# A change to a kernel

A Trainium2 kernel in raw Bass. Each change is traced through the code before it is run; then its result is given, and at the end why.

## The inputs

The reference program's inputs, by name, type and shape:

~~~text
x: float32 [32, 64, 1024]
cond_128: float32 [32, 128]
L0_cond_W0: float32 [128, 128]
L0_cond_b0: float32 [128]
L0_cond_W1: float32 [128, 128]
L0_cond_b1: float32 [128]
L0_cond_W2: float32 [128, 8]
L0_cond_b2: float32 [8]
L0_cond_weight: float32 [8, 64, 64, 1]
L0_cond_bias_k: float32 [8, 64]
L0_ffn_W_base: float32 [1024, 1024]
L0_ffn_gate_W: float32 [8, 1024]
L0_ffn_A: float32 [8, 8, 1024]
L0_ffn_B: float32 [8, 1024, 8]
~~~

## The kernel

This version passes the check below. Parts that the changes do not touch are left out, as marked.

~~~python
import concourse.bass as bass
from concourse import mybir
from contextlib import ExitStack
F32 = mybir.dt.float32
F32R = mybir.dt.float32r
U32 = mybir.dt.uint32
I32 = mybir.dt.int32
ACT = mybir.ActivationFunctionType
ALU = mybir.AluOpType
AX = mybir.AxisListType
P = 128
BATCH, CH, D = 32, 64, 1024
TOK = BATCH * CH
TILES = TOK // P
PAIRS = TILES // 2
KC = D // P
HALF = D // 2
HC = KC // 2
K = 8
E, R = 8, 8
ER = E * R
SCALING = 2.0
HID = 128
GZ = E + ER
GW = 2 * GZ
OG = P // K // 2
NG = CH // OG
REP = P // K
AGG_BANK = 2
BLK = HC * HALF
PIECE = BLK // 2
C_EMB, C_W0, C_W1, C_W2 = 0, 32, 160, 288
C_B0, C_B1, C_B2 = 296, 297, 298
C_MLP = 306
C_BK = 306
C_WL = C_BK + CH
C_ALL = C_WL + NG * P
BT = 512
BIAS_PARTS = TOK // BT
B21, B11, B12, B22 = range(4)
W_BLOCKS = [(1, 0), (0, 0), (0, 1), (1, 1)]
G_LOW, G_HIGH, G_DIFF = range(3)
SLOT_A12, SLOT_A11, SLOT_A21, SLOT_A22 = 0, 1, 2, 3
SLOT_S1, SLOT_S2, SLOT_S4, SLOT_S3 = 2, 0, 1, 2
GATE_STEPS = 17
UNITS = 2 * TILES
def build(nc, x, wq, gq, bt, small, out):
    x_t = x.rearrange("b c h -> (b c) h").rearrange("(t p) h -> t p h", p=P)
    out_t = out.rearrange("b c h -> (b c) h").rearrange("(t p) h -> t p h", p=P)
    with ExitStack() as ctx:
        def sb(name, shape, dt=F32):
            return ctx.enter_context(nc.sbuf_tensor(name, shape, dt))
        def ps(name):
            return ctx.enter_context(nc.psum_tensor(name, [P, 512], F32))
        def sem(name):
            return ctx.enter_context(nc.semaphore(name))
        arena = sb("arena", [P, 8 * BLK])
        arena_at = nc.lookup_mloc(arena).addr
        def place(name, n, shape, dt=F32, shift=0):
            return nc.alloc_sbuf_tensor_at(name, shape, dt, offset=arena_at + (n * BLK + shift) * 4)
# ... lines 61 to 120 left out
        lora_t = sb("lora_t", [P, 2, P], F32R)
        x_ps, y2_ps, z_ps, w_ps = ps("x_ps"), ps("y2_ps"), ps("z_ps"), ps("w_ps")
        y_ps = [ps(f"y_ps{h}") for h in range(2)]
        g_ps = ps("g_ps")
        t_ps = ps("t_ps")
        agg_ps = [z_ps, x_ps, w_ps, y2_ps]
        mlp_loaded = sem("mlp_loaded")
        par_loaded = sem("par_loaded")
# ... lines 129 to 140 left out
        mlp_g = sem("mlp_g")
        att_step = sem("att_step")
        att_exped = sem("att_exped")
        att_mm = sem("att_mm")
        diag_ready = sem("diag_ready")
        bias_in_ready = sem("bias_in_ready")
        bias_mm = sem("bias_mm")
        bias_ready = sem("bias_ready")
        agg_mm = sem("agg_mm")
        agg_ready = sem("agg_ready")
# ... lines 151 to 176 left out
        def first_prod(p):
            return 7 * p + 1
        def first_evac(p):
            return 8 * p - 4
        def first_op(p):
            return 7 * p - 1
        def half(h):
            return slice(h * HALF, (h + 1) * HALF)
        def piece(w, n):
            return w[:, n * PIECE:(n + 1) * PIECE]
        def unit_half(n):
            return 1 - n % 2
# ... lines 189 to 191 left out
            def load_xr(tile, h):
                sp.dma_start(x_raw[:, h, :], x_t[tile][:, half(h)]).then_inc(xr_loaded[h], 16)
            def load_xn(tile, parity):
                for i in range(2):
                    sp.dma_start(x_nat[:, parity, i, :], x_t[tile + i]).then_inc(xn_loaded[parity], 16)
            def store(tile, parity, i, h):
                sp.dma_start(out_t[tile + i][:, half(h)], x_nat[:, parity, i, half(h)]).then_inc(out_stored, 16)
            def load_w(b):
                for n in range(2):
                    at = b * BLK + n * PIECE
                    sp.dma_start(piece(w_raw[b], n), wq[:, at:at + PIECE]).then_inc(w_loaded[2 * b + n], 16)
# ... lines 203 to 233 left out
            def step(p, more=True, first=False):
                parity, t, x_free, base = p % 2, 2 * p, 4 * p, first_evac(p)
                if more:
                    sp.wait_ge(x_lo_ready, x_free + 4)
                    load_xr(t + 2, 0)
                if not first:
                    sp.wait_ge(evac, base - 1)
                    store(t - 2, 1 - parity, 1, 0)
                    sp.wait_ge(evac, base)
                    store(t - 2, 1 - parity, 1, 1)
                if more:
                    sp.wait_ge(x_lo_ready, x_free + 5)
                    load_xr(t + 3, 1)
                    sp.wait_ge(out_stored, 64 * p)
                    load_xn(t + 2, 1 - parity)
                    sp.wait_ge(x_lo_ready, x_free + 6)
                    load_xr(t + 3, 0)
                if more is True:
                    sp.wait_ge(x_lo_ready, x_free + 7)
                    load_xr(t + 4, 1)
                sp.wait_ge(evac, base + 4)
                store(t, parity, 0, 0)
                sp.wait_ge(evac, base + 5)
                store(t, parity, 0, 1)
# ... lines 258 to 288 left out
            def x_low(p, n):
                h = unit_half(n)
                pool.wait_ge(x_hi_ready, 4 * p + n + 1)
                nc.gpsimd.tensor_tensor(x_lo[:, h, :], x_raw[:, h, :], x_hi[:, h, :].bitcast(F32),
                                        ALU.subtract).then_inc(x_lo_ready, 1)
            def difference(dst, a, b):
                for k in range(HC):
                    cols = slice(k * HALF, (k + 1) * HALF)
                    nc.gpsimd.tensor_tensor(dst[:, cols], a[:, cols], b[:, cols], ALU.subtract).then_inc(t_step, 1)
# ... lines 298 to 323 left out
        def _(act):
            def x_high(p, n, first=False):
                h = unit_half(n)
                act.wait_ge(xr_loaded[h], (2 * p + n // 2 + 1) * 16)
                if not first:
                    act.wait_ge(y_mm, 4 * p + n - 1)
                nc.scalar.activation(x_hi[:, h, :], x_raw[:, h, :], ACT.Copy).then_inc(x_hi_ready, 1)
            def w_high(b, n):
                act.wait_ge(w_loaded[2 * b + n], 16)
                nc.scalar.activation(piece(w_hi[b], n), piece(w_raw[b], n), ACT.Copy).then_inc(w_hi_ready, 1)
            def t_high(dst, src):
                for n in range(2):
                    nc.scalar.activation(piece(dst, n), piece(src, n), ACT.Copy).then_inc(t_hi_ready, 1)
            def block_high(p, i, first=False):
                if not first:
                    act.wait_ge(y_mm, 4 * p + 2 * i - 2)
                for s in range(2):
                    rows = slice(CH * s, CH * (s + 1))
                    nc.scalar.activation(blk_hi[rows, i, rows],
                                         agg[rows, bass.ds(2 * p + i, 1), :].rearrange("p t c -> p (t c)"),
                                         ACT.Copy).then_inc(blk_hi_ready, 1)
            def y_high(slot, p, n, free=None):
                if free is not None:
                    act.wait_ge(prod_done, free)
                act.wait_ge(y_ready, 4 * p + n + 1)
                nc.scalar.activation(op_hi[:, slot, :], y32[:, n // 2, unit_half(n), :],
                                     ACT.Copy).then_inc(op_hi_ready, 1)
            def s_high(slot, src, ready, free):
                act.wait_ge(prod_done, free)
                act.wait_ge(s_ready, ready)
                nc.scalar.activation(op_hi[:, slot, :], src, ACT.Copy).then_inc(op_hi_ready, 1)
            def ratio_exp(p):
                for i in range(2):
                    act.wait_ge(gate_step, GATE_STEPS * p + 4 + i)
                    nc.scalar.activation(ratio[:, i, :], top[:, i, 0:1], ACT.Exp, bias=top[:, i, 1:2],
                                         scale=-1.0).then_inc(ratio_ready, 1)
            def lora_copy(p, first=False):
                act.wait_ge(lora_t_mm, p + 1)
                if not first:
                    act.wait_ge(lora_done, 4 * p)
                nc.scalar.activation(lora_t[:, :, :].rearrange("p i c -> p (i c)"), t_ps[:, 0:2 * P],
                                     ACT.Copy).then_inc(lora_t_ready, 1)
            def bias_copy(n, bank):
                act.wait_ge(bias_mm, n + 1)
                nc.scalar.activation(bias[:, n * BT:(n + 1) * BT], bank[:, 0:BT], ACT.Copy).then_inc(bias_ready, 1)
            def step(p, more=True, first=False):
                base = first_prod(p)
                if more:
                    x_high(p + 1, 1)
                    block_high(p + 1, 1)
                y_high(SLOT_A22, p, 2, base)
                s_high(SLOT_S1, s12[:, 0, :], 4 * (p - 1) + 1, base)
                if first:
                    act.wait_ge(t_step, 16)
                    t_high(t2_hi, t2)
                s_high(SLOT_S2, s12[:, 1, :], 4 * (p - 1) + 2, base + 1)
                s_high(SLOT_S4, y32[:, 0, 1, :], 4 * (p - 1) + 4, base + 2)
                if more:
                    x_high(p + 1, 2)
                s_high(SLOT_S3, y32[:, 1, 0, :], 4 * (p - 1) + 3, base + 3)
                ratio_exp(p)
                if more:
                    x_high(p + 1, 3)
                    y_high(SLOT_A12, p + 1, 0, base + 5)
                    if more is True:
                        block_high(p + 2, 0)
                        x_high(p + 2, 0)
                    y_high(SLOT_A11, p + 1, 1, base + 6)
                lora_copy(p)
            nc.scalar.preload_act_table(ACT.Gelu)
            act.wait_ge(mlp_loaded, 16)
            for layer, at in ((0, C_B0), (1, C_B1)):
                act.wait_ge(mlp_mm, layer + 1)
                nc.scalar.activation(act_g[:, layer, :], t_ps[:, BATCH * layer:BATCH * (layer + 1)], ACT.Gelu,
                                     bias=par[:, at:at + 1]).then_inc(mlp_g, 1)
            nc.scalar.preload_act_table(ACT.Exp)
            act.wait_ge(att_step, 1)
            nc.scalar.activation(att_exp[:, :], t_ps[0:BATCH, 64:64 + K], ACT.Exp, bias=att_max[:, 0:1],
                                 accum_out=att_sum[:, 0:1]).then_inc(att_exped, 1)
            x_high(0, 0, first=True)
            x_high(0, 1, first=True)
            act.wait_ge(g_loaded, 16)
            for i in range(2):
                nc.scalar.activation(g_w[:, i, :, 0:GZ], g_raw[:, HC * i:HC * (i + 1), :],
                                     ACT.Copy).then_inc(g_hi_ready, 1)
            for g in range(NG // AGG_BANK):
                act.wait_ge(agg_mm, g + 1)
                n = AGG_BANK * OG
                src = agg_ps[g][:, 0:n * TILES].rearrange("p (o t) -> p t o", o=n)
                nc.scalar.activation(agg[:, :, n * g:n * (g + 1)], src, ACT.Copy).then_inc(agg_ready, 1)
            act.wait_ge(zeros_ready, 2)
            act.wait_ge(agg_ready, NG // AGG_BANK)
            block_high(0, 0, first=True)
            bias_copy(0, g_ps)
            block_high(0, 1, first=True)
            w_high(B21, 0)
            w_high(B21, 1)
            bias_copy(1, w_ps)
            y_high(SLOT_A12, 0, 0)
            y_high(SLOT_A11, 0, 1)
            bias_copy(2, y2_ps)
            bias_copy(3, t_ps)
            w_high(B11, 0)
            w_high(B11, 1)
            x_high(0, 2)
            x_high(0, 3)
            w_high(B12, 0)
            w_high(B12, 1)
            w_high(B22, 0)
            w_high(B22, 1)
            act.wait_ge(g_diff_ready, 1)
            nc.scalar.activation(g_w[:, G_DIFF, :, 0:GZ], g_diff[:, :, :], ACT.Copy).then_inc(g_hi_ready, 1)
            act.wait_ge(consts, 8)
            nc.scalar.activation(ident_r[:, :], ident[:, :], ACT.Copy).then_inc(ident_ready, 1)
            y_high(SLOT_A22, 0, 2)
            y_high(SLOT_A21, 0, 3)
            block_high(1, 0)
            x_high(1, 0)
            act.wait_ge(bt_loaded, 32)
            nc.scalar.activation(b_hi[:, :], b_raw[:, :], ACT.Copy).then_inc(b_hi_ready, 1)
            x_high(1, 1)
            block_high(1, 1)
            act.wait_ge(t_step, 4)
            act.wait_ge(g_lo_ready, 3)
            t_high(t1_hi, t1)
            x_high(1, 2)
            ratio_exp(0)
            act.wait_ge(t_step, 12)
            act.wait_ge(t_lo_ready, 2)
            t_high(t3_hi, t3)
            y_high(SLOT_A12, 1, 0, 4)
            x_high(1, 3)
            y_high(SLOT_A11, 1, 1, 4)
            act.wait_ge(t_step, 16)
            act.wait_ge(prod_done, 7)
            t_high(t4_hi, t4)
            block_high(2, 0)
            x_high(2, 0)
            lora_copy(0, first=True)
            step(1, first=True)
            with act.Fori(2, PAIRS - 2) as p:
                step(p)
            step(PAIRS - 2, more=1)
            step(PAIRS - 1, more=False)
        @block.vector
        def _(dve):
            def w_low(b, n):
                dve.wait_ge(w_hi_ready, 2 * b + n + 1)
                nc.vector.tensor_tensor(piece(w_lo[b], n), piece(w_raw[b], n), piece(w_hi[b], n).bitcast(F32),
                                        ALU.subtract).then_inc(w_lo_ready, 1)
            def t_low(dst, src, high, before):
                for n in range(2):
                    dve.wait_ge(t_hi_ready, before + n + 1)
                    nc.vector.tensor_tensor(piece(dst, n), piece(src, n), piece(high, n).bitcast(F32),
                                            ALU.subtract).then_inc(t_lo_ready, 1)
            def block_low(p, i):
                dve.wait_ge(blk_hi_ready, 4 * p + 2 * i + 2)
                for s in range(2):
                    rows = slice(CH * s, CH * (s + 1))
                    nc.vector.tensor_tensor(blk_lo[rows, i, rows],
                                            agg[rows, bass.ds(2 * p + i, 1), :].rearrange("p t c -> p (t c)"),
                                            blk_hi[rows, i, rows].bitcast(F32),
                                            ALU.subtract).then_inc(blk_lo_ready, 1)
            def y_bias(p, n):
                i, h = n // 2, unit_half(n)
                dve.wait_ge(y_mm, 4 * p + n + 1)
                cols = bass.ds((2 * p + i) * P, P)
                nc.vector.tensor_tensor(y32[:, i, h, :].rearrange("p (k c) -> p k c", c=P),
                                        y_ps[h][:, :].rearrange("p (k c) -> p k c", c=P),
                                        bias[:, None, cols].to_broadcast([P, HC, P]),
                                        ALU.add).then_inc(y_ready, 1)
            def op_low(slot, src, ready):
                dve.wait_ge(op_hi_ready, ready)
                nc.vector.tensor_tensor(op_lo[:, slot, :], src, op_hi[:, slot, :].bitcast(F32),
                                        ALU.subtract).then_inc(op_lo_ready, 1)
            def y_low(slot, n, ready):
                op_low(slot, y32[:, n // 2, unit_half(n), :], ready)
            def add_to(parity, i, h, bank):
                cols = x_nat[:, parity, i, half(h)]
                nc.vector.tensor_tensor(cols, bank[:, :], cols, ALU.add).then_inc(evac, 1)
            def gating(p, first=False):
                base = GATE_STEPS * p
                g_v = g_ps[:, 0:2 * GW].rearrange("p (i c) -> p i c", i=2)
                nc.vector.tensor_copy(zg[:, :, :], g_v[:, :, GZ:GW]).then_inc(gate_step, 1)
                dve.wait_ge(gate_step, base + 1)
                nc.vector.tensor_tensor(zg[:, :, 0:E], zg[:, :, 0:E], g_v[:, :, 0:E], ALU.add).then_inc(gate_step, 1)
                dve.wait_ge(gate_step, base + 2)
                nc.vector.tensor_tensor(zg[:, 0, E:GZ], zg[:, 0, E:GZ], g_v[:, 0, E:GZ],
                                        ALU.add).then_inc(gate_step, 1)
                for i in range(2):
                    nc.vector.max(top[:, i, :], zg[:, i, 0:E]).then_inc(gate_step, 1)
                dve.wait_ge(gate_step, base + 5)
                nc.vector.tensor_tensor(zg[:, 1, E:GZ], zg[:, 1, E:GZ], g_v[:, 1, E:GZ],
                                        ALU.add).then_inc(gate_step, 1)
                for i in range(2):
                    nc.vector.max_index(top_at[:, i, :], top[:, i, :], zg[:, i, 0:E]).then_inc(gate_step, 1)
                dve.wait_ge(ratio_ready, 2 * (p + 1))
                nc.vector.tensor_scalar(denom[:, :, :], ratio[:, :, :], 1.0, 1.0 / SCALING,
                                        ALU.add, ALU.mult).then_inc(gate_step, 1)
                dve.wait_ge(gate_step, base + 8)
                nc.vector.tensor_tensor(onehot[:, :, :, :], expert_no[:, None, None, :].to_broadcast([P, 2, 2, E]),
                                        top_at[:, :, 0:2, None].to_broadcast([P, 2, 2, E]),
                                        ALU.is_equal).then_inc(gate_step, 1)
                dve.wait_ge(gate_step, base + 9)
                nc.vector.reciprocal(weight[:, :, 0:1], denom[:, :, :]).then_inc(gate_step, 1)
                dve.wait_ge(gate_step, base + 11)
                nc.vector.tensor_tensor(weight[:, :, 1:2], weight[:, :, 0:1], ratio[:, :, :],
                                        ALU.mult).then_inc(gate_step, 1)
                dve.wait_ge(gate_step, base + 12)
                nc.vector.tensor_tensor(gate2[:, :, :, :], onehot[:, :, :, :],
                                        weight[:, :, :, None].to_broadcast([P, 2, 2, E]),
                                        ALU.mult).then_inc(gate_step, 1)
                dve.wait_ge(gate_step, base + 13)
                nc.vector.tensor_tensor(gate[:, :, :], gate2[:, :, 0, :], gate2[:, :, 1, :],
                                        ALU.add).then_inc(gate_step, 1)
                dve.wait_ge(gate_step, base + 14)
# ... lines 540 to 547 left out
                dve.wait_ge(gate_step, base + 16)
                nc.vector.tensor_tensor(lora_split[:, :, 1, :], lora[:, :, :], lora_split[:, :, 0, :].bitcast(F32),
                                        ALU.subtract).then_inc(gate_step, 1)
            def step(p, parity, j, more=True, first=False):
                prod, ev, op, s = first_prod(p), first_evac(p), first_op(p), 4 * (p - 1)
                if not first:
                    dve.wait_ge(prod_done, prod)
                    dve.wait_ge(evac, ev - 2)
                    add_to(1 - parity, 1, 0, x_ps)
                y_bias(p, 2)
                y_bias(p, 3)
                if not first:
                    dve.wait_ge(lora_done, 4 * p)
                    add_to(1 - parity, 1, 1, x_ps)
                dve.wait_ge(y_ready, 4 * p + 4)
                nc.vector.tensor_tensor(s12[:, 0, :], y32[:, 1, 0, :], y32[:, 1, 1, :], ALU.add).then_inc(s_ready, 1)
                y_low(SLOT_A22, 2, op + 1)
                dve.wait_ge(s_ready, s + 1)
                nc.vector.tensor_tensor(s12[:, 1, :], s12[:, 0, :], y32[:, 0, 0, :],
                                        ALU.subtract).then_inc(s_ready, 1)
                op_low(SLOT_S1, s12[:, 0, :], op + 2)
                nc.vector.tensor_tensor(y32[:, 1, 0, :], y32[:, 0, 0, :], y32[:, 1, 0, :],
                                        ALU.subtract).then_inc(s_ready, 1)
                dve.wait_ge(s_ready, s + 2)
                nc.vector.tensor_tensor(y32[:, 0, 1, :], y32[:, 0, 1, :], s12[:, 1, :],
                                        ALU.subtract).then_inc(s_ready, 1)
                if more:
                    block_low(p + 1, 1)
                op_low(SLOT_S2, s12[:, 1, :], op + 3)
                dve.wait_ge(prod_done, prod + 2)
                dve.wait_ge(xn_loaded[parity], 32 * (j + 1))
                add_to(parity, 0, 0, x_ps)
                op_low(SLOT_S4, y32[:, 0, 1, :], op + 4)
                if first:
                    t_low(t2_lo, t2, t2_hi, 6)
                dve.wait_ge(prod_done, prod + 3)
                add_to(parity, 1, 1, y2_ps)
                op_low(SLOT_S3, y32[:, 1, 0, :], op + 5)
                if more:
                    dve.wait_ge(op_lo_ready, op + 4)
                    y_bias(p + 1, 0)
                dve.wait_ge(prod_done, prod + 4)
                gating(p)
                if more:
                    y_bias(p + 1, 1)
                dve.wait_ge(prod_done, prod + 5)
                add_to(parity, 0, 1, x_ps)
                if more:
                    y_low(SLOT_A12, 0, op + 6)
                    if more is True:
                        block_low(p + 2, 0)
                    y_low(SLOT_A11, 1, op + 7)
                dve.wait_ge(lora_done, 4 * p + 1)
                dve.wait_ge(evac, ev + 1)
                add_to(parity, 0, 0, z_ps)
                dve.wait_ge(lora_done, 4 * p + 2)
                dve.wait_ge(evac, ev + 3)
                add_to(parity, 0, 1, y2_ps)
                dve.wait_ge(lora_done, 4 * p + 3)
                add_to(parity, 1, 0, w_ps)
            dve.wait_ge(mlp_mm, 3)
            nc.vector.tensor_reduce(att_max[:, 0:1], t_ps[0:BATCH, 64:64 + K], AX.X, ALU.max,
                                    negate=True).then_inc(att_step, 1)
            dve.wait_ge(att_exped, 1)
            nc.vector.reciprocal(att_inv[:, :], att_sum[:, :]).then_inc(att_step, 1)
            dve.wait_ge(att_step, 2)
            nc.vector.tensor_scalar(att_rep[:, :, :], att_exp[:, None, :].to_broadcast([BATCH, REP, K]),
                                    att_inv[:, 0:1], None, ALU.mult).then_inc(att_step, 1)
            dve.wait_ge(att_mm, 1)
            nc.vector.tensor_copy(att_t[:, :], t_ps[:, 96:96 + BATCH]).then_inc(att_step, 1)
            dve.wait_ge(att_step, 4)
            dve.wait_ge(consts, 7)
            for s in range(2):
                rows = slice(CH * s, CH * (s + 1))
                att_s = att_t[rows, :].rearrange("p (t s) -> p t s", s=2)[:, :, s]
                nc.vector.tensor_tensor(att_diag[rows, :, :],
                                        group_mask[rows, OG * s:OG * (s + 1), None].to_broadcast([CH, OG, TILES]),
                                        att_s[:, None, :].to_broadcast([CH, OG, TILES]),
                                        ALU.mult).then_inc(diag_ready, 1)
            def bias_product(n):
                per = BATCH // BIAS_PARTS
                if n >= 2:
                    dve.wait_ge(bias_mm, n - 1)
                nc.vector.tensor_tensor(bias_in[:, n % 2, :].rearrange("k (b c) -> k b c", c=CH),
                                        att_t[0:K, n * per:(n + 1) * per, None].to_broadcast([K, per, CH]),
                                        par[0:K, None, C_BK:C_BK + CH].to_broadcast([K, per, CH]),
                                        ALU.mult).then_inc(bias_in_ready, 1)
            dve.wait_ge(par_loaded, 16)
            bias_product(0)
            bias_product(1)
            dve.wait_ge(g_hi_ready, 2)
            for i in range(2):
                nc.vector.tensor_tensor(g_w[:, i, :, GZ:GW], g_raw[:, HC * i:HC * (i + 1), :],
                                        g_w[:, i, :, 0:GZ].bitcast(F32), ALU.subtract).then_inc(g_lo_ready, 1)
            block_low(0, 0)
            block_low(0, 1)
            bias_product(2)
            bias_product(3)
            dve.wait_ge(bias_ready, 1)
            w_low(B21, 0)
            y_bias(0, 0)
            y_low(SLOT_A12, 0, 1)
            y_bias(0, 1)
            w_low(B21, 1)
            y_low(SLOT_A11, 1, 2)
            for n in range(2):
                w_low(B11, n)
            nc.vector.tensor_tensor(g_diff[:, :, :], g_raw[:, HC:KC, :], g_raw[:, 0:HC, :],
                                    ALU.subtract).then_inc(g_diff_ready, 1)
            for b in (B12, B22):
                for n in range(2):
                    w_low(b, n)
            y_bias(0, 2)
            y_low(SLOT_A22, 2, 3)
            y_bias(0, 3)
            y_low(SLOT_A21, 3, 4)
            dve.wait_ge(g_hi_ready, 3)
            nc.vector.tensor_tensor(g_w[:, G_DIFF, :, GZ:GW], g_diff[:, :, :], g_w[:, G_DIFF, :, 0:GZ].bitcast(F32),
                                    ALU.subtract).then_inc(g_lo_ready, 1)
            block_low(1, 0)
            dve.wait_ge(b_hi_ready, 1)
            nc.vector.tensor_tensor(b_lo[:, :], b_raw[:, :], b_hi[:, :].bitcast(F32),
                                    ALU.subtract).then_inc(b_lo_ready, 1)
            block_low(1, 1)
            t_low(t1_lo, t1, t1_hi, 0)
            dve.wait_ge(bias_ready, BIAS_PARTS)
            y_bias(1, 0)
            dve.wait_ge(expert_ready, 1)
            dve.wait_ge(prod_done, 6)
            gating(0, first=True)
            y_bias(1, 1)
            t_low(t3_lo, t3, t3_hi, 2)
            y_low(SLOT_A12, 0, 5)
            y_low(SLOT_A11, 1, 6)
            t_low(t4_lo, t4, t4_hi, 4)
            block_low(2, 0)
            dve.wait_ge(xn_loaded[0], 32)
            for n, (i, h, bank) in enumerate(((0, 0, z_ps), (0, 1, x_ps), (1, 0, w_ps), (1, 1, y2_ps))):
                dve.wait_ge(lora_done, n + 1)
                add_to(0, i, h, bank)
            step(1, 1, 0, first=True)
            with dve.Fori(1, PAIRS // 2 - 1) as j:
                step(2 * j, 0, j)
                step(2 * j + 1, 1, j)
            step(PAIRS - 2, 0, PAIRS // 2 - 1, more=1)
            step(PAIRS - 1, 1, PAIRS // 2 - 1, more=False)
            dve.wait_ge(prod_done, first_prod(PAIRS))
            dve.wait_ge(evac, first_evac(PAIRS) - 2)
            add_to(1, 1, 0, x_ps)
            dve.wait_ge(lora_done, 4 * PAIRS)
            add_to(1, 1, 1, x_ps)
        @block.tensor
        def _(pe):
            def gate_small(i, g, slot, k, low, start=False):
                cols = slice(k * P, (k + 1) * P)
                if low:
                    nc.tensor.matmul(g_ps[:, i * GW:i * GW + GZ], op_lo[:, slot, cols], g_w[:, g, k, 0:GZ],
                                     start=False, stop=False, skip_group_check=True)
                else:
                    nc.tensor.matmul(g_ps[:, i * GW:(i + 1) * GW], op_hi[:, slot, cols], g_w[:, g, k, :],
                                     start=start, stop=False, skip_group_check=True)
            def y_small(p, at):
                n, c, which = at // 12, at % 12 // 3, at % 3
                i, h = n // 2, unit_half(n)
                cols = slice(c * P, (c + 1) * P)
                if at % 12 == 0:
                    pe.wait_ge(x_lo_ready, 4 * p + n + 1)
                    if n % 2 == 0:
                        pe.wait_ge(blk_lo_ready, 4 * p + 2 * i + 2)
                    if not (isinstance(p, int) and 4 * p + n < 2):
                        pe.wait_ge(y_ready, 4 * p + n - 1)
                src = x_lo if which == 2 else x_hi
                by = blk_lo if which == 1 else blk_hi
                mm = nc.tensor.matmul(y_ps[h][:, cols], src[:, h, cols], by[:, i, :], start=(which == 0),
                                      stop=(which == 2), skip_group_check=True)
                if at % 12 == 11:
                    mm.then_inc(y_mm, 1)
            def product(dst, slot, high, low, start, between, by_piece=None):
                for k in range(HC):
                    cols = slice(k * P, (k + 1) * P)
                    w = slice(k * HALF, (k + 1) * HALF)
                    if by_piece is not None and k % 2 == 0:
                        pe.wait_ge(w_lo_ready, by_piece + k // 2 + 1)
                    nc.tensor.matmul(dst[:, :], op_hi[:, slot, cols], high[:, w], start=(start and k == 0),
                                     stop=False, skip_group_check=True)
                    between(3 * k)
                    nc.tensor.matmul(dst[:, :], op_hi[:, slot, cols], low[:, w], start=False, stop=False,
                                     skip_group_check=True)
                    between(3 * k + 1)
                    mm = nc.tensor.matmul(dst[:, :], op_lo[:, slot, cols], high[:, w], start=False, stop=False,
                                          skip_group_check=True)
                    if k == HC - 1:
                        mm.then_inc(prod_done, 1)
                    between(3 * k + 2)
            def lora_half(i, h, bank, between):
                nc.tensor.matmul(bank[:, :], lora_t[:, i, :], b_hi[:, half(h)], start=False, stop=False,
                                 skip_group_check=True)
                between(0)
                nc.tensor.matmul(bank[:, :], lora_t[:, i, :], b_lo[:, half(h)], start=False, stop=False,
                                 skip_group_check=True).then_inc(lora_done, 1)
                between(1)
            def transpose_lora(p, i):
                if i == 0:
                    pe.wait_ge(gate_step, GATE_STEPS * (p + 1))
                    if not isinstance(p, int):
                        pe.wait_ge(lora_t_ready, p)
                    elif p > 0:
                        pe.wait_ge(lora_t_ready, p)
                mm = nc.tensor.matmul(t_ps[:, i * P:(i + 1) * P],
                                      lora_split[:, i, :, :].rearrange("p a c -> p (a c)"), ident_r[:, :],
                                      start=True, stop=True, skip_group_check=True)
                if i == 1:
                    mm.then_inc(lora_t_mm, 1)
            def none(at):
                pass
            def step(p, more=True, first=False):
                prod, ev, op = first_prod(p), first_evac(p), first_op(p)
                def gates_and_y(i, g, slot, y_from, start):
                    def between(at):
                        k, r = at // 3, at % 3
                        if r < 2:
                            gate_small(i, g, slot, k, low=(r == 1), start=(start and at == 0))
                        elif more:
                            y_small(p + 1, y_from + k)
                    return between
                def only_y(y_from):
                    def between(at):
                        if more:
                            y_small(p + 1, y_from + at)
                    return between
                between_a12 = gates_and_y(0, G_HIGH, SLOT_A12, 0, True)
                pe.wait_ge(op_lo_ready, op - 1)
                pe.wait_ge(gate_step, GATE_STEPS * (p - 1) + 6)
                pe.wait_ge(evac, 1 if first else ev - 4)
                def between_p2(at):
                    between_a12(at)
                    if at == 5 and not first:
                        pe.wait_ge(evac, ev - 1)
                        lora_half(1, 1, x_ps, none)
                product(z_ps, SLOT_A12, w_hi[B21], w_lo[B21], True, between_p2)
                pe.wait_ge(op_lo_ready, op)
                pe.wait_ge(evac, ev)
                product(x_ps, SLOT_A11, w_hi[B11], w_lo[B11], True,
                        gates_and_y(0, G_LOW, SLOT_A11, 4, False))
                pe.wait_ge(op_lo_ready, op + 2)
                if first:
                    pe.wait_ge(t_lo_ready, 2)
                product(y2_ps, SLOT_S1, t1_hi, t1_lo, True, gates_and_y(1, G_LOW, SLOT_S1, 8, True))
                if first:
                    pe.wait_ge(t_lo_ready, 6)
                    pe.wait_ge(g_lo_ready, 3)
                product(w_ps, SLOT_A22, t4_hi, t4_lo, True, gates_and_y(1, G_DIFF, SLOT_A22, 12, False))
                pe.wait_ge(op_lo_ready, op + 3)
                pe.wait_ge(evac, ev + 1)
                if first:
                    pe.wait_ge(t_lo_ready, 8)
                product(x_ps, SLOT_S2, t2_hi, t2_lo, False, only_y(16))
                pe.wait_ge(op_lo_ready, op + 4)
                pe.wait_ge(evac, ev + 2)
                def between_p3(at):
                    if at < 10:
                        only_y(28)(at)
                    else:
                        transpose_lora(p, at - 10)
                product(y2_ps, SLOT_S4, w_hi[B22], w_lo[B22], False, between_p3)
                pe.wait_ge(op_lo_ready, op + 5)
                pe.wait_ge(evac, ev + 3)
                def between_p7(at):
                    if at < 10:
                        only_y(38)(at)
                    if at == 4:
                        pe.wait_ge(lora_t_ready, p + 1)
                        lora_half(0, 0, z_ps, none)
                    if at == 6:
                        lora_half(0, 1, y2_ps, none)
                    if at == 8:
                        lora_half(1, 0, w_ps, none)
                product(x_ps, SLOT_S3, t3_hi, t3_lo, False, between_p7)
            def warm(n):
                for _ in range(n):
                    nc.tensor.matmul(y_ps[0][:, :], ones_r[:, :], ones_r[:, None, :].to_broadcast([P, 4, P]),
                                     start=True, stop=True)
            def bias_group(n, bank):
                pe.wait_ge(bias_in_ready, n + 1)
                nc.tensor.matmul(bank[:, 0:BT], ones[:, :], bias_in[:, n % 2, :],
                                 start=True, stop=True).then_inc(bias_mm, 1)
            pe.wait_ge(ones_ready, 1)
            warm(5)
            pe.wait_ge(mlp_loaded, 16)
            nc.tensor.matmul(t_ps[:, 0:BATCH], par[:, C_W0:C_W0 + HID], par[:, C_EMB:C_EMB + BATCH],
                             start=True, stop=True).then_inc(mlp_mm, 1)
            warm(1)
            pe.wait_ge(mlp_g, 1)
            nc.tensor.matmul(t_ps[:, BATCH:2 * BATCH], par[:, C_W1:C_W1 + HID], act_g[:, 0, :],
                             start=True, stop=True).then_inc(mlp_mm, 1)
            warm(2)
            pe.wait_ge(mlp_g, 2)
            pe.wait_ge(consts, 1)
            nc.tensor.matmul(t_ps[0:BATCH, 64:64 + K], act_g[:, 1, :], par[:, C_W2:C_W2 + K],
                             start=True, stop=False)
            nc.tensor.matmul(t_ps[0:BATCH, 64:64 + K], ones[0:1, 0:BATCH], par[0:1, C_B2:C_B2 + K],
                             start=False, stop=True).then_inc(mlp_mm, 1)
            warm(2)
            pe.wait_ge(att_step, 3)
            pe.wait_ge(consts, 5)
            nc.tensor.matmul(t_ps[:, 96:96 + BATCH], att_rep[:, :, :].rearrange("b o k -> b (o k)"),
                             ident32[:, :], start=True, stop=True).then_inc(att_mm, 1)
            warm(2)
            pe.wait_ge(par_loaded, 16)
            pe.wait_ge(diag_ready, 2)
            for g in range(NG):
                bank = agg_ps[g // AGG_BANK]
                at = g % AGG_BANK * OG * TILES
                mm = nc.tensor.matmul(bank[:, at:at + OG * TILES], par[:, C_WL + P * g:C_WL + P * (g + 1)],
                                      att_diag[:, :, :].rearrange("p o t -> p (o t)"), start=True, stop=True)
                if g % AGG_BANK == AGG_BANK - 1:
                    mm.then_inc(agg_mm, 1)
            bias_group(0, g_ps)
            warm(2)
            for at in range(24):
                y_small(0, at)
            pe.wait_ge(agg_ready, NG // AGG_BANK)
            bias_group(1, w_ps)
            bias_group(2, y2_ps)
            pe.wait_ge(att_step, 4)
            bias_group(3, t_ps)
            pe.wait_ge(op_lo_ready, 1)
            pe.wait_ge(g_lo_ready, 2)
            pe.wait_ge(bias_ready, 1)
            def between_q0(at):
                if at % 3 < 2:
                    gate_small(0, G_HIGH, SLOT_A12, at // 3, low=(at % 3 == 1), start=(at == 0))
                else:
                    y_small(0, 24 + at // 3)
            def between_q1(at):
                if at % 3 < 2:
                    gate_small(0, G_LOW, SLOT_A11, at // 3, low=(at % 3 == 1))
                else:
                    y_small(0, 28 + at // 3)
            def between_q3(at):
                if at < 4:
                    y_small(0, 44 + at)
                else:
                    y_small(1, at - 4)
            def between_q4(at):
                if at % 3 < 2:
                    gate_small(1, G_LOW, SLOT_A21, at // 3, low=(at % 3 == 1), start=(at == 0))
                else:
                    y_small(1, 8 + at // 3)
            def between_q5(at):
                if at % 3 < 2:
                    gate_small(1, G_HIGH, SLOT_A22, at // 3, low=(at % 3 == 1))
                else:
                    y_small(1, 12 + at // 3)
            def between_q7(at):
                if at < 10:
                    y_small(1, 28 + at)
                else:
                    transpose_lora(0, at - 10)
            product(z_ps, SLOT_A12, w_hi[B21], w_lo[B21], True, between_q0, by_piece=0)
            pe.wait_ge(op_lo_ready, 2)
            product(z_ps, SLOT_A11, w_hi[B11], w_lo[B11], False, between_q1, by_piece=2)
            product(x_ps, SLOT_A11, w_hi[B12], w_lo[B12], True, lambda at: y_small(0, 32 + at), by_piece=4)
            product(x_ps, SLOT_A12, w_hi[B22], w_lo[B22], False, between_q3, by_piece=6)
            pe.wait_ge(op_lo_ready, 4)
            pe.wait_ge(bias_ready, 4)
            product(w_ps, SLOT_A21, w_hi[B11], w_lo[B11], True, between_q4)
            product(w_ps, SLOT_A22, w_hi[B21], w_lo[B21], False, between_q5)
            product(y2_ps, SLOT_A21, w_hi[B12], w_lo[B12], True, lambda at: y_small(1, 16 + at))
            pe.wait_ge(ident_ready, 1)
            product(y2_ps, SLOT_A22, w_hi[B22], w_lo[B22], False, between_q7)
            pe.wait_ge(lora_t_ready, 1)
            pe.wait_ge(b_lo_ready, 1)
            for n, (i, h, bank) in enumerate(((0, 0, z_ps), (0, 1, x_ps), (1, 0, w_ps), (1, 1, y2_ps))):
                lora_half(i, h, bank, lambda at: y_small(1, 38 + 2 * n + at))
            y_small(1, 46)
            y_small(1, 47)
            step(1, first=True)
            with pe.Fori(2, PAIRS - 2) as p:
                step(p)
            step(PAIRS - 2)
            step(PAIRS - 1, more=False)
            pe.wait_ge(evac, first_evac(PAIRS) - 1)
            lora_half(1, 1, x_ps, none)
def kernel(**inputs):
    import numpy as np
    import concourse.bacc as bacc
    from concourse import mybir as mb
    from concourse.bass_utils import run_bass_kernel_spmd
    a = {k: np.asarray(v) for k, v in inputs.items()}
    wt = a["L0_ffn_W_base"].T.reshape(2, HC, P, 2, HALF).transpose(2, 0, 3, 1, 4).reshape(P, 2, 2, BLK)
    wq = np.stack([wt[:, i, j] for i, j in W_BLOCKS], axis=1).reshape(P, 4 * BLK)
    gq = np.concatenate([a["L0_ffn_gate_W"], a["L0_ffn_A"].reshape(ER, D)], axis=0).T
    gq = gq.reshape(KC, P, GZ).transpose(1, 0, 2).reshape(P, KC * GZ)
    bt = a["L0_ffn_B"].transpose(0, 2, 1).reshape(ER, D)
    small = np.zeros((P, C_ALL), np.float32)
    small[:, C_EMB:C_EMB + BATCH] = a["cond_128"].T
    small[:, C_W0:C_W0 + HID] = a["L0_cond_W0"]
    small[:, C_W1:C_W1 + HID] = a["L0_cond_W1"]
    small[:, C_W2:C_W2 + K] = a["L0_cond_W2"]
    small[:, C_B0] = a["L0_cond_b0"]
    small[:, C_B1] = a["L0_cond_b1"]
    small[0, C_B2:C_B2 + K] = a["L0_cond_b2"]
    small[0:K, C_BK:C_BK + CH] = a["L0_cond_bias_k"]
    wl = a["L0_cond_weight"].reshape(K, NG, OG, CH).transpose(2, 0, 1, 3).reshape(CH, NG, CH)
    for s in range(2):
        view = small[CH * s:CH * (s + 1), C_WL:C_ALL]
        for g in range(NG):
            view[:, P * g + CH * s:P * g + CH * (s + 1)] = wl[:, g]
    nc = bacc.Bacc("TRN2", target_bir_lowering=False, num_devices=1)
    arrays = {"x_in": a["x"], "wq_in": wq, "gq_in": gq, "bt_in": bt, "small_in": small}
    arrays = {k: np.ascontiguousarray(v) for k, v in arrays.items()}
    aps = [nc.dram_tensor(k, v.shape, mb.dt.from_np(v.dtype), kind="ExternalInput").ap() for k, v in arrays.items()]
    out = nc.dram_tensor("out_0", (BATCH, CH, D), mb.dt.float32, kind="ExternalOutput").ap()
    build(nc, *aps, out)
    r = run_bass_kernel_spmd(nc, [arrays], core_ids=[0])
    return r.results[0]["out_0"]
~~~

## The check

Each version is built for the chip and then run in the instruction-level simulator with its race detector on. The run must end, and the outputs must be finite and agree with the reference within bounds. A version can fail by a data race, a semaphore race, a deadlock, NaN or inf, wrong values, a read of memory that it has not written, or a refusal by the build. The simulator fills memory that was never written with NaN and refuses most reads of bytes that still belong to an earlier tile.

## Change 1, to the kernel above

~~~diff
--- before.py
+++ after.py
@@ -418,11 +418,8 @@
             block_high(0, 1, first=True)
             w_high(B21, 0)
             w_high(B21, 1)
-            bias_copy(1, w_ps)
             y_high(SLOT_A12, 0, 0)
             y_high(SLOT_A11, 0, 1)
-            bias_copy(2, y2_ps)
-            bias_copy(3, t_ps)
             w_high(B11, 0)
             w_high(B11, 1)
             x_high(0, 2)
@@ -431,12 +428,15 @@
             w_high(B12, 1)
             w_high(B22, 0)
             w_high(B22, 1)
+            bias_copy(1, w_ps)
             act.wait_ge(g_diff_ready, 1)
             nc.scalar.activation(g_w[:, G_DIFF, :, 0:GZ], g_diff[:, :, :], ACT.Copy).then_inc(g_hi_ready, 1)
             act.wait_ge(consts, 8)
             nc.scalar.activation(ident_r[:, :], ident[:, :], ACT.Copy).then_inc(ident_ready, 1)
+            bias_copy(2, y2_ps)
             y_high(SLOT_A22, 0, 2)
             y_high(SLOT_A21, 0, 3)
+            bias_copy(3, t_ps)
             block_high(1, 0)
             x_high(1, 0)
             act.wait_ge(bt_loaded, 32)
@@ -642,7 +642,6 @@
             block_low(0, 0)
             block_low(0, 1)
             bias_product(2)
-            bias_product(3)
             dve.wait_ge(bias_ready, 1)
             w_low(B21, 0)
             y_bias(0, 0)
@@ -657,6 +656,7 @@
             for b in (B12, B22):
                 for n in range(2):
                     w_low(b, n)
+            bias_product(3)
             y_bias(0, 2)
             y_low(SLOT_A22, 2, 3)
             y_bias(0, 3)
@@ -670,7 +670,6 @@
                                     ALU.subtract).then_inc(b_lo_ready, 1)
             block_low(1, 1)
             t_low(t1_lo, t1, t1_hi, 0)
-            dve.wait_ge(bias_ready, BIAS_PARTS)
             y_bias(1, 0)
             dve.wait_ge(expert_ready, 1)
             dve.wait_ge(prod_done, 6)
@@ -685,6 +684,7 @@
             for n, (i, h, bank) in enumerate(((0, 0, z_ps), (0, 1, x_ps), (1, 0, w_ps), (1, 1, y2_ps))):
                 dve.wait_ge(lora_done, n + 1)
                 add_to(0, i, h, bank)
+            dve.wait_ge(bias_ready, BIAS_PARTS)
             step(1, 1, 0, first=True)
             with dve.Fori(1, PAIRS // 2 - 1) as j:
                 step(2 * j, 0, j)
@@ -867,10 +867,6 @@
             for at in range(24):
                 y_small(0, at)
             pe.wait_ge(agg_ready, NG // AGG_BANK)
-            bias_group(1, w_ps)
-            bias_group(2, y2_ps)
-            pe.wait_ge(att_step, 4)
-            bias_group(3, t_ps)
             pe.wait_ge(op_lo_ready, 1)
             pe.wait_ge(g_lo_ready, 2)
             pe.wait_ge(bias_ready, 1)
@@ -907,14 +903,20 @@
             product(z_ps, SLOT_A12, w_hi[B21], w_lo[B21], True, between_q0, by_piece=0)
             pe.wait_ge(op_lo_ready, 2)
             product(z_ps, SLOT_A11, w_hi[B11], w_lo[B11], False, between_q1, by_piece=2)
+            bias_group(1, w_ps)
             product(x_ps, SLOT_A11, w_hi[B12], w_lo[B12], True, lambda at: y_small(0, 32 + at), by_piece=4)
+            bias_group(2, y2_ps)
             product(x_ps, SLOT_A12, w_hi[B22], w_lo[B22], False, between_q3, by_piece=6)
+            pe.wait_ge(att_step, 4)
+            bias_group(3, t_ps)
             pe.wait_ge(op_lo_ready, 4)
-            pe.wait_ge(bias_ready, 4)
+            pe.wait_ge(bias_ready, 2)
             product(w_ps, SLOT_A21, w_hi[B11], w_lo[B11], True, between_q4)
             product(w_ps, SLOT_A22, w_hi[B21], w_lo[B21], False, between_q5)
+            pe.wait_ge(bias_ready, 3)
             product(y2_ps, SLOT_A21, w_hi[B12], w_lo[B12], True, lambda at: y_small(1, 16 + at))
             pe.wait_ge(ident_ready, 1)
+            pe.wait_ge(bias_ready, 4)
             product(y2_ps, SLOT_A22, w_hi[B22], w_lo[B22], False, between_q7)
             pe.wait_ge(lora_t_ready, 1)
             pe.wait_ge(b_lo_ready, 1)
~~~

### Trace

1. Hunks in order.
 - ACT, first hunk: `bias_copy(1, w_ps)`, `bias_copy(2, y2_ps)` and `bias_copy(3, t_ps)` leave their early places (wait `bias_mm`, write `bias`, increment `bias_ready`).
 - ACT, second hunk: copy 1 goes after `w_high(B22, 1)`, copy 2 after `ident_r`, copy 3 after `y_high(SLOT_A21, 0, 3)` and before `block_high(1, 0)`.
 - DVE: `bias_product(3)` moves behind the `w_low` loop (buffer `bias_in[:, 1]`); the wait `bias_ready >= BIAS_PARTS` moves from before `y_bias(1, 0)` to before `step(1, ...)`.
 - PE: `bias_group(1..3)` move between the first products, group 3 with its `att_step` wait after the fourth; the `bias_ready` wait of 4 splits into 2, 3 and 4.

2. Bias columns: BT = 512 and P = 128, so each part covers four tiles, or two pairs. `y_bias(1, n)` reads columns from (2+i)*128 up to 512, all in part 0. DVE still has `dve.wait_ge(bias_ready, 1)` before `y_bias(0, 0)`. The first reader of part 1 is `y_bias(2, 0)` inside `step(1)`, behind the moved wait of 4. The early release is covered.

3. Does `bias_in` get overwritten too soon? `bias_product(2)` waits `bias_mm >= 1`, and `bias_product(3)` waits `bias_mm >= 2`, set by `bias_group(1)`, the reader of slot 1. Group 3 waits `bias_in_ready >= 4`. These orders hold.

4. PSUM banks. Groups 1 and 2 reuse `w_ps` and `y2_ps`, which ACT read for `agg`; `pe.wait_ge(agg_ready, NG // AGG_BANK)` remains earlier on PE. The first product into `w_ps` waits `bias_ready >= 2`, the first into `y2_ps` waits 3, and the transpose into `t_ps` in `between_q7` follows the wait of 4. `att_step >= 4` guards group 3 against the copy out of `t_ps`. No bank conflict appears.

5. Can PE reach `bias_group(1)`? Product q0 needs `w_lo_ready` 1 and 2 and, in `y_small(0, 24)`, `x_lo_ready >= 3`, `blk_lo_ready >= 4` and `y_ready >= 1`. q1 needs `w_lo_ready` 3 and 4 and `op_lo_ready` 2. ACT issues `w_high(B21)`, `y_high` for slots A12 and A11, `w_high(B11)` and `x_high(0, 2)` before any moved copy. The DVE counterparts come before `bias_product(3)`. Group 1 runs, `bias_mm` becomes 2, and ACT copy 1 and DVE `bias_product(3)` pass.

6. q2 needs `w_lo_ready` 5 and 6 and `x_lo_ready >= 4` at `y_small(0, 36)`. ACT's `x_high(0, 3)` and `w_high(B12)` precede copy 1. Group 2 waits `bias_in_ready >= 3`, met by `bias_product(2)`; `bias_mm` becomes 3.

7. q3 is `product(x_ps, SLOT_A12, ..., between_q3, by_piece=6)`. At at = 0..3 it issues `y_small(0, 44..47)`, making `y_mm` 4. At at = 4 it calls `y_small(1, 0)`: p = 1, n = 0, so PE waits `x_lo_ready >= 5`, then `blk_lo_ready >= 6` and `y_ready >= 3`. This is in the middle of q3, before the moved `bias_group(3, t_ps)`.

8. Who supplies those values? `x_low(1, 0)` on the pool waits `x_hi_ready >= 5`. ACT's increments are `x_high(0, 0)`, `(0, 1)`, `(0, 2)`, `(0, 3)`, then `x_high(1, 0)` as the fifth. Likewise `block_low(1, 0)` waits `blk_hi_ready >= 6`; blocks (0,0) and (0,1) give 4, so `block_high(1, 0)` is required. Both now sit behind `bias_copy(3, t_ps)`.

9. What does copy 3 need? `act.wait_ge(bias_mm, n + 1)` with n = 3 is `bias_mm >= 4`. Only four groups increment it, and the fourth follows q3 on PE. Could another ACT point pass it? No: the Trainium skill's PSUM page makes the ScalarE queue strict FIFO, and the wait stands ahead of both producers in ACT's stream.

10. The cycle closes: PE in q3 waits for `x_lo_ready` 5; the pool waits for `x_hi_ready` 5; ACT waits for `bias_mm` 4; PE issues that group only after q3. DVE stalls as well, at `block_low(1, 0)`. Pool's call order is partly left out, but `x_low`'s printed wait suffices, and the `blk_lo_ready` branch is wholly printed.

11. Weighing: steps 2 to 4 close the buffer and bank questions, with no race before the stall. The circular wait depends on program order and holds on every schedule. The forecast is a deadlock during the fourth prologue product.

Verdict before the run: it deadlocks (chance of passing: 2 in 100).

### Result

The version deadlocked.

~~~text
DeadlockException: Deadlock detected!
simulate(): machine quiescent with 17 timeline(s) still parked — deadlock:
  core 0 I-101: parked on SemWait { wait: SyncWait { sync_type: semaphore, id: 142, ant_name: Some("b_lo_ready"), wait_mode: sem_ge_imm, wait_value: Some(1), wait_reg: None }, receive_overhead_ns: 0 }
  core 0 I-1674: parked on SemWait { wait: SyncWait { sync_type: semaphore, id: 144, ant_name: Some("x_lo_ready"), wait_mode: sem_ge_imm, wait_value: Some(5), wait_reg: None }, receive_overhead_ns: 12 }
  core 0 I-276: parked on SemWait { wait: SyncWait { sync_type: semaphore, id: 143, ant_name: Some("x_hi_ready"), wait_mode: sem_ge_imm, wait_value: Some(5), wait_reg: None }, receive_overhead_ns: 35 }
  core 0 I-400: parked on SemWait { wait: SyncWait { sync_type: semaphore, id: 129, ant_name: Some("bias_mm"), wait_mode: sem_ge_imm, wait_value: Some(4), wait_reg: None }, receive_overhead_ns: 8 }
  core 0 I-774: parked on SemWait { wait: SyncWait { sync_type: semaphore, id: 145, ant_name: Some("blk_hi_ready"), wait_mode: sem_ge_imm, wait_value: Some(6), wait_reg: None }, receive_overhead_ns: 7 }
[cut]
~~~

## Trying a fix

Steps 7 to 10 found it: I-1674 (`x_lo_ready` 5), I-276 (`x_hi_ready` 5), I-400 (`bias_mm` 4) and I-774 (`blk_hi_ready` 6) are its PE, pool, ACT and DVE waits. Group 3 must precede q3; `bias_product(3)` needs only group 1.

~~~diff
--- before.py
+++ after.py
@@ -907,7 +907,7 @@
             product(x_ps, SLOT_A11, w_hi[B12], w_lo[B12], True, lambda at: y_small(0, 32 + at), by_piece=4)
             bias_group(2, y2_ps)
-            product(x_ps, SLOT_A12, w_hi[B22], w_lo[B22], False, between_q3, by_piece=6)
             pe.wait_ge(att_step, 4)
             bias_group(3, t_ps)
+            product(x_ps, SLOT_A12, w_hi[B22], w_lo[B22], False, between_q3, by_piece=6)
             pe.wait_ge(op_lo_ready, 4)
             pe.wait_ge(bias_ready, 2)
~~~

`bias_mm` reaches 4 before q3. Its first four `y_small` calls give `y_mm` 4, so `y_bias(0, 3)` frees `y_high(SLOT_A21, 0, 3)`; copy 3, `block_high(1, 0)` and `x_high(1, 0)` then pass. PE now awaits `bias_in_ready` 4 before q3, behind `w_low(B22, 1)`, which by the printed code needs nothing from q3. Left-out arena placements could hide a race on the later bias operands; that risk looks small. Chance of passing: 83 in 100.

The patched version passed the check.

The pass confirms that issuing group 3 ahead of q3 cures the deadlock; no chip ran the patched version. "Group 3 must precede q3" is too strong: a call from `between_q3` before `at == 4` would also break the ring. The patch gives up starting q3 before `bias_product(3)`; groups 1 and 2 and all copies stay moved.

## Why change 1 failed

The deciding rule is a wait that stands, in an in-order stream, ahead of work that it needs, here through other engines. The Trainium skill's PSUM page gives the order for ACT: the ScalarE queue is strict FIFO. In the original kernel `bias_group(3, t_ps)` came before every product, so copy 3 never depended on one.

A chip would hang as well (not run): these waits are unsatisfiable semaphore waits, which the Trainium skill's debugging-hangs page lists as a cause of hangs.

The trace in hindsight. The forecast of the trace was right. Steps 7 to 10 decided it and hold. Step 10 says that the pool's call order is partly left out; in fact none of the pool's calls to `x_low` is printed. The step rests on the printed wait in `x_low` instead, and the message bears that wait out. The failing run stops before the end, so it does not test all of steps 2 to 4. The patched version keeps the waits those steps name, moves group 3 earlier, and passes in the simulator.

To carry over. When a PE group or the ACT copy that drains it is moved, check every wait that PE meets before the group, those inside interleaved products included: nothing that such a wait needs, directly or through another engine, may sit behind that copy in ACT's in-order queue.
